# A change to a kernel

A Trainium2 kernel in raw Bass. Each change is traced through the code before it is run; then its result is given, and at the end why.

## The inputs

From the reference program:

~~~python
kernel_name = 'mk_adaln_d1_jaxref_r8_0240f4'
_drawn_inputs = setup_inputs
def setup_inputs(seed: int=0):
    np.random.seed(seed)
    _w = jnp.asarray
    def _L0_attn_setup():
        import jax, jax.numpy as jnp
        import numpy as np
        N_LAYER = 12
        N_HEAD = 16
        N_EMBD = 128
        key = jax.random.key(seed)
        k0, k1, k2 = jax.random.split(key, 3)
        B, T, C = (4, 256, N_EMBD)
        inputs_embeds = jax.random.normal(k0, (B, T, C), dtype=jnp.float32)
        Wqkv = jax.random.normal(k1, (N_LAYER, 3 * C, C), dtype=jnp.float32) * 0.0002
        bqkv = jnp.zeros((N_LAYER, 3 * C), dtype=jnp.float32)
        Wproj = jax.random.normal(k2, (N_LAYER, C, C), dtype=jnp.float32) * 0.0002
        bproj = jnp.zeros((N_LAYER, C), dtype=jnp.float32)
        return {'inputs_embeds': inputs_embeds, 'Wqkv': Wqkv, 'bqkv': bqkv, 'Wproj': Wproj, 'bproj': bproj}
    _L0_attn_in = _L0_attn_setup()
    def _L0_ffn_setup():
        import jax, jax.numpy as jnp
        import numpy as np
        TOP_K = 2
        EPS = 1e-09
        key = jax.random.key(seed)
        ks = jax.random.split(key, 6)
        B, T, D, H, E = (4, 256, 128, 256, 8)
        x = jax.random.normal(ks[0], (B, T, D), dtype=jnp.float32)
        Wg = jax.random.normal(ks[1], (E, D), dtype=jnp.float32) * 0.02
        W1 = jax.random.normal(ks[2], (E, 2 * H, D), dtype=jnp.float32) * 0.02
        b1 = jax.random.normal(ks[3], (E, 2 * H), dtype=jnp.float32) * 0.02
        Wo = jax.random.normal(ks[4], (D, H), dtype=jnp.float32) * 0.02
        bo = jax.random.normal(ks[5], (D,), dtype=jnp.float32) * 0.02
        return {'x': x, 'Wg': Wg, 'W1': W1, 'b1': b1, 'Wo': Wo, 'bo': bo}
    _L0_ffn_in = _L0_ffn_setup()
    _L0_c = _w((lambda *s: np.random.randn(*s).astype(np.float32) * 0.05)(8, 128))
    _L0_wmod = _w((lambda *s: np.random.randn(*s).astype(np.float32) * 0.05)(128, 6 * 128) * 128 ** (-0.5))
    _d = {'L0_attn_inputs_embeds': _L0_attn_in['inputs_embeds'], 'L0_attn_Wqkv': _L0_attn_in['Wqkv'], 'L0_attn_bqkv': _L0_attn_in['bqkv'], 'L0_attn_Wproj': _L0_attn_in['Wproj'], 'L0_attn_bproj': _L0_attn_in['bproj'], 'L0_ffn_Wg': _L0_ffn_in['Wg'], 'L0_ffn_W1': _L0_ffn_in['W1'], 'L0_ffn_b1': _L0_ffn_in['b1'], 'L0_ffn_Wo': _L0_ffn_in['Wo'], 'L0_ffn_bo': _L0_ffn_in['bo'], 'L0_c': _L0_c, 'L0_wmod': _L0_wmod}
    _x0 = _d['L0_attn_inputs_embeds']
    _d['L0_attn_inputs_embeds'] = jax.random.normal(jax.random.fold_in(jax.random.key(seed), 1), (8, 256, 128), dtype=_x0.dtype)
    del _x0
    return _d
def setup_inputs(seed=0):
    import zlib
    import numpy as np
    out = dict(_drawn_inputs(seed))
    spreads = {'L0_attn_bqkv': (0.0, 0.8), 'L0_attn_bproj': (0.0, 0.1)}
    factors = {'L0_attn_Wqkv': 8.0,
     'L0_attn_Wproj': 8.0,
     'L0_ffn_Wg': 8.0,
     'L0_ffn_W1': 8.0,
     'L0_ffn_b1': 23.559,
     'L0_ffn_Wo': 8.0,
     'L0_ffn_bo': 26.937}
    for name, (base, spread) in spreads.items():
        noise = np.random.default_rng([zlib.crc32(name.encode()), seed]).standard_normal(out[name].shape)
        drawn = base * np.exp(spread * noise) if base else spread * noise
        out[name] = jnp.asarray(drawn.astype(out[name].dtype))
    for name, factor in factors.items():
        out[name] = (out[name] * factor).astype(out[name].dtype)
    return out
~~~

## The kernel

This version passes the check below. Parts that the changes do not touch are left out, as marked.

~~~python
from contextlib import ExitStack
import numpy as np
import concourse.bass as bass
from concourse import mybir
P = 128
ALU = mybir.AluOpType
ACT = mybir.ActivationFunctionType
AX = mybir.AxisListType
F32 = mybir.dt.float32
F32R = mybir.dt.float32r
LN_EPS = 1e-5
TOPK_EPS = 1e-9
N_HEAD = 16
MIN_GATE = 0.25
def adaln_attention_moe(nc, x, w_layer, b_kv, wg_t, w1_t, b1_t, wo_t, bo_row, c_t, wmod, consts, sel, out):
    NTOK, C = x.shape
    L = w_layer.shape[0]
    E = wg_t.shape[1]
    H1 = w1_t.shape[2]
    HID = H1 // 2
    NJ = HID // P
    B = c_t.shape[1]
    NT = NTOK // P
    TPB = NT // B
    NP = B // 2
    TPP = 2 * TPB
    CH = TPP * P
    assert C == P and CH == 512 and NJ == 2 and L % 2 == 0 and L > 2
    with ExitStack() as ctx:
        def sb(name, shape, dt=F32):
            return ctx.enter_context(nc.sbuf_tensor(name, shape, dt))
        def sem(name):
            return ctx.enter_context(nc.semaphore(name))
        def f32(ap):
            return ap.bitcast(F32)
        bank = ctx.enter_context(nc.psum_tensor("bank", [P, NP, 512], F32))
        half = ctx.enter_context(nc.psum_tensor("half", [P, NP, 512], F32))
        spread_banks, out_bank, back_bank = half[:, 0:2], half[:, 2, :], half[:, 3, :]
        last_out, last_back = (half[:, 2, :], half[:, 0, :]), (half[:, 3, :], half[:, 1, :])
        FRONT, REAR = range(0, NP // 2), range(NP // 2, NP)
# ... lines 41 to 46 left out
        x_sb = sb("x_sb", [P, NT, P])
        c_sb = sb("c_sb", [P, B])
# ... lines 49 to 56 left out
        WCOLS = 4 * P
        w_raw = sb("w_raw", [P, 2, WCOLS + 2])
        bkv_raw = sb("bkv_raw", [P, 2, 2 * P])
        w_hi = sb("w_hi", [P, 2, WCOLS], F32R)
        w_lo = sb("w_lo", [P, 2, WCOLS], F32R)
        bkv = sb("bkv", [P, 2, 2 * P])
        inv_c, b_one = sb("inv_c", [P, 2]), sb("b_one", [P, 2])
        b_mean = sb("b_mean", [P, 2, 2])
        sig_c = sb("sig_c", [P, B])
        silu_c = sb("silu_c", [P, B])
# ... lines 67 to 73 left out
        rstd = sb("rstd", [P, NT])
        mean_rstd = sb("mean_rstd", [P, NT])
        shift = sb("shift", [P, NT])
# ... lines 77 to 100 left out
        comb_r = sb("comb_r", [P, NT, E], F32R)
        comb_t = sb("comb_t", [2 * E, NTOK], F32R)
        kv_flat = kv[:].rearrange("p q b n -> p (q b n)")
        x_flat = x_sb[:].rearrange("p t c -> p (t c)")
        sig = kv_flat[:, 0:2 * CH].rearrange("p (s c) -> p s c", s=2)
        ff_t = kv_flat[:, 2 * CH:3 * CH]
        g = x_flat[:, 0:NJ * CH].rearrange("p (j c) -> p j c", j=NJ)
        acc = gv[:].rearrange("p q n -> p (q n)").rearrange("p (j c) -> p j c", j=NJ)
        gm = [m[:].rearrange("p t c -> p (t c)")[:, k * CH * NJ:(k + 1) * CH * NJ]
              .rearrange("p (j c) -> p j c", j=NJ) for m in (w, w_t) for k in range(2)]
        names = """w_in bkv_in w_ready out_ready out_stored consts_built rstd_done mean_rstd_done shift_done
            w_split w1_round w1_ready mv_done eps_done small_in sel_ready w1_in t_ready gm_ready wo_done
            acc_step mv2_done eps2_done rstd2_done shift2_done h_hi_ready h_split_rear w_done wt_mm
            mod_copied gram_mm t_hi_ready wt_copied gram_copied kv_done q_done kv_ready q_ready gv_done
            gv_ready m_done m_ready s_done s_hi_ready s_ready t_done wmod_in silu_done mod_mm const_in
            tg_t_ready tg_mm tg_ready attn_mm z2_dve z2_act h_mm h_ready logit_mm comb_mm sig_ready b_done
            g_ready a_done cb_done ff_ready back_done h_split comb_split comb_copied c_in silu_sig t_made
            t_grown below_top gate_exp mod_step stats_done x1_ready stats2_done logit_copied gate_step""".split()
        S = {n: sem(n) for n in names}
        block = ctx.enter_context(nc.Block())
        def count(layer, p):
            return layer * NP + (p + 1)
        def first_chunk(n):
            return isinstance(n, int) and n == 0
        def chunk(n, size):
            return slice(n * size, (n + 1) * size) if isinstance(n, int) else bass.ds(n * size, size)
        x_in = [sem(f"x_in{p}") for p in range(NP)]
        @block.sync
        def _(sp):
            def load_x(p):
                sp.dma_start(x_sb[:, p * TPP:(p + 1) * TPP, :],
                             x[p * CH:(p + 1) * CH].rearrange("(t p) c -> p t c", p=P)).then_inc(x_in[p], 16)
            def load_layer(layer, slot):
                sp.dma_start(w_raw[:, slot, :], w_layer[layer]).then_inc(S["w_in"], 16)
                sp.dma_start(bkv_raw[:, slot, :], b_kv[layer].partition_broadcast(P)).then_inc(S["bkv_in"], 16)
            load_x(0)
            load_x(1)
            load_layer(0, 0)
            load_x(2)
            load_x(3)
            sp.wait_ge(S["w_in"], 16)
            sp.wait_ge(S["bkv_in"], 16)
            load_layer(1, 1)
            with sp.Fori(0, L // 2 - 1) as i:
                for slot in range(2):
                    prepared = sp.snap(i * 2 + (slot + 1))
                    landed = sp.snap(i * 32 + 16 * (slot + 2))
                    sp.wait_ge(x_in[0], 16)
                    sp.wait_ge(S["w_ready"], prepared)
                    sp.wait_ge(S["w_in"], landed)
                    sp.wait_ge(S["bkv_in"], landed)
                    load_layer(i * 2 + (slot + 2), slot)
            out_v = out.rearrange("(n t p) c -> n p t c", t=TPP, p=P)
            for n in range(NP - 1):
                sp.wait_ge(S["out_ready"], n + 1)
                sp.dma_start(out_v[n], x1[:, n * TPP:(n + 1) * TPP, :]).then_inc(S["out_stored"], 16)
            for b in range(2):
                sp.wait_ge(S["out_ready"], NP + b)
                tiles = slice((NP - 1) * TPP + b * TPB, (NP - 1) * TPP + (b + 1) * TPB)
                sp.dma_start(out_v[NP - 1][:, b * TPB:(b + 1) * TPB, :], x1[:, tiles, :]
                             ).then_inc(S["out_stored"], 16)
            sp.wait_ge(S["out_stored"], 16 * (NP + 1))
        @block.gpsimd
        def _(pool):
            nc.gpsimd.memset(neg_half[:], -0.5)
            nc.gpsimd.memset(inv_c[:], 1.0 / P).then_inc(S["consts_built"], 1)
            pool.wait_ge(S["consts_built"], 1)
            def make_rstd(p, mv_sem, eps_sem, rstd_sem):
                tiles = slice(p * TPP, (p + 1) * TPP)
                pool.wait_ge(S[mv_sem], (p + 1) * TPP)
                nc.gpsimd.tensor_scalar(var_eps[:, tiles], mean_var[:, tiles, 1], LN_EPS, None,
                                        ALU.add).then_inc(S[eps_sem], 1)
                pool.wait_ge(S[eps_sem], p + 1)
                nc.gpsimd.tensor_tensor(rstd[:, tiles], var_eps[:, tiles], neg_half[:, 0:TPP],
                                        ALU.pow).then_inc(S[rstd_sem], 1)
            def make_shift(p):
                tiles = slice(p * TPP, (p + 1) * TPP)
                pool.wait_ge(S["rstd_done"], p + 1)
                nc.gpsimd.tensor_tensor(mean_rstd[:, tiles], mean_var[:, tiles, 0], rstd[:, tiles],
                                        ALU.mult).then_inc(S["mean_rstd_done"], 1)
                pool.wait_ge(S["mean_rstd_done"], p + 1)
                nc.gpsimd.tensor_scalar(shift[:, tiles], mean_rstd[:, tiles], -1.0, 1.0,
                                        ALU.mult, ALU.add).then_inc(S["shift_done"], 1)
            def prepare(layer, slot, expert=None):
                pool.wait_ge(S["w_in"], layer * 16 + 16)
                pool.wait_ge(S["bkv_in"], layer * 16 + 16)
                nc.gpsimd.tensor_tensor(b_mean[:, slot, :], w_raw[:, slot, WCOLS:WCOLS + 2], inv_c[:], ALU.mult)
                nc.gpsimd.tensor_scalar(bkv[:, slot, :], bkv_raw[:, slot, :], 1.0 / P, None, ALU.mult)
                nc.gpsimd.tensor_copy(w_hi[:, slot, :], w_raw[:, slot, 0:WCOLS]).then_inc(S["w_split"], 1)
                pool.wait_ge(S["w_split"], layer + 1)
                nc.gpsimd.tensor_tensor(w_lo[:, slot, :], w_raw[:, slot, 0:WCOLS], f32(w_hi[:, slot, :]),
                                        ALU.subtract).then_inc(S["w_ready"], 1)
                if expert is not None:
                    of = bass.ds(expert, 1)
                    nc.gpsimd.tensor_copy(w1_hi[:, of, :], w1_sb[:, of, :]).then_inc(S["w1_round"], 1)
                    pool.wait_ge(S["w1_round"], expert + 1)
                    nc.gpsimd.tensor_tensor(b_one[:], inv_c[:], inv_c[:], ALU.mult)
                    nc.gpsimd.tensor_tensor(w1_lo[:, of, :], w1_sb[:, of, :], f32(w1_hi[:, of, :]),
                                            ALU.subtract).then_inc(S["w1_ready"], 1)
            make_rstd(0, "mv_done", "eps_done", "rstd_done")
            make_shift(0)
            make_rstd(1, "mv_done", "eps_done", "rstd_done")
            make_shift(1)
            prepare(0, 0)
            for p in REAR:
                make_rstd(p, "mv_done", "eps_done", "rstd_done")
                make_shift(p)
            prepare(1, 1)
            pool.wait_ge(S["small_in"], 80)
            nc.gpsimd.tensor_copy(sel_r[:], sel_raw[:].rearrange("k (e p) -> k e p", e=E)
                                  ).then_inc(S["sel_ready"], 1)
            pool.wait_ge(S["w1_in"], 16)
            with pool.Fori(0, E // 2) as i:
                for slot in range(2):
                    pool.wait_ge(S["t_ready"], (i * 2 + (slot + 2)) * NP)
                    prepare(i * 2 + (slot + 2), slot, expert=i * 2 + slot)
            for layer in range(E + 2, L):
                pool.wait_ge(S["t_ready"], layer * NP)
                prepare(layer, layer % 2)
            def add_expert(n, e):
                pool.wait_ge(S["gm_ready"], n * E + (e + 1))
                if e == 1:
                    if not first_chunk(n):
                        pool.wait_ge(S["wo_done"], n)
                    nc.gpsimd.tensor_tensor(acc, gm[0], gm[1], ALU.add).then_inc(S["acc_step"], 1)
                else:
                    pool.wait_ge(S["acc_step"], n * (E - 1) + (e - 1))
                    nc.gpsimd.tensor_tensor(acc, acc, gm[e % 4], ALU.add).then_inc(S["acc_step"], 1)
            def minus_mean(p):
                make_rstd(p, "mv2_done", "eps2_done", "rstd2_done")
                tiles = slice(p * TPP, (p + 1) * TPP)
                pool.wait_ge(S["rstd2_done"], p + 1)
                nc.gpsimd.tensor_tensor(mean_rstd[:, tiles], mean_var[:, tiles, 0], rstd[:, tiles],
                                        ALU.mult).then_inc(S["mean_rstd_done"], 1)
                pool.wait_ge(S["mean_rstd_done"], NP + (p + 1))
                nc.gpsimd.tensor_scalar(shift[:, tiles], mean_rstd[:, tiles], -1.0, None,
                                        ALU.mult).then_inc(S["shift2_done"], 1)
            def rest_h(p):
                pool.wait_ge(S["h_hi_ready"], p + 1)
                toks = slice(p * CH, (p + 1) * CH)
                nc.gpsimd.tensor_tensor(h_lo[:, toks], h_t[:, toks], f32(h_hi[:, toks]),
                                        ALU.subtract).then_inc(S["h_split_rear"], 1)
            for p in FRONT:
                minus_mean(p)
# ... lines 245 to 255 left out
            def chunk_tail(n):
                for e in range(3, E):
                    add_expert(n, e)
            def next_head(n):
                for e in range(1, 3):
                    add_expert(n, e)
# ... lines 262 to 267 left out
        @block.tensor
        def _(pe):
            def split_mm(dst, a_hi, a_lo, b_hi, b_lo):
                nc.tensor.matmul(dst, a_hi, b_hi, start=True, stop=False)
                nc.tensor.matmul(dst, a_hi, b_lo, start=False, stop=False)
                return nc.tensor.matmul(dst, a_lo, b_hi, start=False, stop=True)
            def turn_tiles(dst, tiles):
                for t, tile in enumerate(tiles):
                    last = nc.tensor.transpose(dst[:, t * P:(t + 1) * P], tile, ident)
                return last
            def moments(pairs):
                for p in pairs:
                    pe.wait_ge(S["w_done"], (p + 1) * TPP)
                    turn_tiles(bank[:, p], [w[:, p * TPP + t, :] for t in range(TPP)]).then_inc(S["wt_mm"], 1)
                    if p == 0:
                        pe.wait_ge(S["mod_copied"], 1)
                    for b in range(2):
                        for t in range(TPB):
                            tile = w[:, p * TPP + b * TPB + t, :]
                            last = nc.tensor.matmul(half[:, p, b * P:(b + 1) * P], tile, tile,
                                                    start=(t == 0), stop=(t == TPB - 1))
                    last.then_inc(S["gram_mm"], 1)
            WQ, WKV, WP = slice(0, P), slice(P, 3 * P), slice(3 * P, 4 * P)
            def make_kvq(pairs, layer, slot, first=False):
                if pairs is FRONT:
                    pe.wait_ge(S["w_ready"], layer + 1)
                for p in pairs:
                    pe.wait_ge(S["t_hi_ready"], count(layer, p))
                    if first:
                        pe.wait_ge(S["wt_copied"], p + 1)
                        pe.wait_ge(S["gram_copied"], p + 1)
                    outs = [bank[:, p, b * 2 * P:(b + 1) * 2 * P] for b in range(2)]
                    for b in range(2):
                        hi = t_hi[:, p, b * P:(b + 1) * P]
                        nc.tensor.matmul(outs[b], hi, w_hi[:, slot, WKV], start=(b == 0), stop=False,
                                         skip_group_check=True)
                        nc.tensor.matmul(outs[b], hi, w_lo[:, slot, WKV], start=False, stop=False,
                                         skip_group_check=True)
                    q = half[:, p, 0:2 * P]
                    nc.tensor.matmul(q, w_hi[:, slot, WQ], t_hi[:, p, :], start=True, stop=False)
                    nc.tensor.matmul(q, w_lo[:, slot, WQ], t_hi[:, p, :], start=False, stop=False)
                    pe.wait_ge(S["t_ready"], count(layer, p))
                    for b in range(2):
                        last = nc.tensor.matmul(outs[b], t_lo[:, p, b * P:(b + 1) * P], w_hi[:, slot, WKV],
                                                start=False, stop=(b == 1), skip_group_check=True)
                    last.then_inc(S["kv_done"], 1)
                    nc.tensor.matmul(q, w_hi[:, slot, WQ], t_lo[:, p, :], start=False,
                                     stop=True).then_inc(S["q_done"], 1)
            def make_gv(pairs, layer):
                for p in pairs:
                    pe.wait_ge(S["kv_ready"], count(layer, p))
                    pe.wait_ge(S["q_ready"], count(layer, p))
                    for b in range(2):
                        last = nc.tensor.matmul(half[:, p, (2 + b) * P:(3 + b) * P], gram[:, 2 * p + b, :],
                                                kv[:, p, b, P:2 * P], start=True, stop=True)
                    last.then_inc(S["gv_done"], 1)
            def make_m(pairs, layer):
                for p in pairs:
                    pe.wait_ge(S["gv_ready"], count(layer, p))
                    for b in range(2):
                        last = nc.tensor.matmul(bank[:, p, b * P:(b + 1) * P], kv[:, p, b, 0:P],
                                                gv[:, p, b * P:(b + 1) * P], start=True, stop=True)
                    last.then_inc(S["m_done"], 1)
            def make_s(pairs, layer):
                for p in pairs:
                    pe.wait_ge(S["m_ready"], count(layer, p))
                    for b in range(2):
                        tb = slice(b * P, (b + 1) * P)
                        last = nc.tensor.matmul(bank[:, p, (2 + b) * P:(3 + b) * P], m_heads[:, p, tb],
                                                q_t[:, p, tb], start=True, stop=True)
                    last.then_inc(S["s_done"], 1)
            def make_t(pairs, layer, slot):
                for p in pairs:
                    pe.wait_ge(S["s_hi_ready"], count(layer, p))
                    grown = half[:, p, 0:2 * P]
                    nc.tensor.matmul(grown, w_hi[:, slot, WP], s_hi[:, p, :], start=True, stop=False)
                    nc.tensor.matmul(grown, w_lo[:, slot, WP], s_hi[:, p, :], start=False, stop=False)
                    pe.wait_ge(S["s_ready"], count(layer, p))
                    nc.tensor.matmul(grown, w_hi[:, slot, WP], s_lo[:, p, :], start=False,
                                     stop=True).then_inc(S["t_done"], 1)
# ... lines 348 to 355 left out
                make_gv(REAR, layer)
                make_t(FRONT, layer, slot)
                make_m(REAR, layer)
            pe.wait_ge(S["wmod_in"], 16)
            pe.wait_ge(S["silu_done"], 1)
            for j in range(6):
                last = nc.tensor.matmul(half[:, 0, j * B:(j + 1) * B], wmod_sb[:, j * P:(j + 1) * P], silu_c[:],
                                        start=True, stop=True)
            last.then_inc(S["mod_mm"], 1)
            pe.wait_ge(S["const_in"], 16)
            moments(FRONT)
            make_kvq(FRONT, 0, 0, first=True)
            make_gv(FRONT, 0)
            make_m(FRONT, 0)
            moments(REAR)
            make_s(FRONT, 0)
            make_kvq(REAR, 0, 0, first=True)
            make_t(FRONT, 0, 0)
            make_gv(REAR, 0)
            make_m(REAR, 0)
            with pe.Fori(0, L // 2 - 1) as i:
                for slot in (1, 0):
                    layer_step(i * 2 + (2 - slot), slot)
            layer_step(L - 1, 1)
            def turn_gain(pairs):
                for p in pairs:
                    pe.wait_ge(S["tg_t_ready"], p + 1)
                    turn_tiles(half[:, p], [tg_t[:, 2 * p + b, :] for b in range(2)]).then_inc(S["tg_mm"], 1)
            def attend(pairs):
                for p in pairs:
                    pe.wait_ge(S["tg_ready"], p + 1)
                    for t in range(TPP):
                        last = nc.tensor.matmul(half[:, p, t * P:(t + 1) * P], w_t[:, p * TPP + t, :],
                                                tg[:, 2 * p + t // TPB, :], start=True, stop=True)
                    last.then_inc(S["attn_mm"], 1)
            def turn_z(p):
                if p == 1:
                    pe.wait_ge(S["z2_dve"], TPP)
                else:
                    pe.wait_ge(S["z2_act"], TPP * (1 if p == 0 else p))
                turn_tiles(half[:, p], [z[:, p * TPP + t, :] for t in range(TPP)]).then_inc(S["h_mm"], 1)
            def logits(p):
                pe.wait_ge(S["h_ready"], 2 * (p + 1))
                for t in range(TPP):
                    tile = p * TPP + t
                    last = nc.tensor.matmul(half[:, p, t * E:(t + 1) * E], h_t[:, tile * P:(tile + 1) * P],
                                            wg_sb[:], start=True, stop=True)
                last.then_inc(S["logit_mm"], 1)
            def turn_weights(pairs):
                for p in pairs:
                    turn_tiles(half[0:2 * E, p], [comb[:, p * TPP + t, :] for t in range(TPP)]
                               ).then_inc(S["comb_mm"], 1)
# ... lines 408 to 421 left out
            def spread(n, e):
                nc.tensor.matmul(spread_banks[:, e % 2, :], sel_r[:, e, :], comb_t[:, chunk(n, CH)],
                                 start=True, stop=True).then_inc(S["cb_done"], 1)
            def project(n):
                pe.wait_ge(S["acc_step"], n * (E - 1) + (E - 1))
                for j in range(NJ):
                    nc.tensor.matmul(out_bank, wo_sb[:, j, :], acc[:, j, :], start=(j == 0), stop=False)
                nc.tensor.matmul(out_bank, bo_sb[:], f32(comb_t[:, chunk(n, CH)]), start=False,
                                 stop=True).then_inc(S["wo_done"], 1)
            def back(n):
                pe.wait_ge(S["ff_ready"], n * 2 + 2)
                turn_tiles(back_bank, [ff_t[:, t * P:(t + 1) * P] for t in range(TPP)]
                           ).then_inc(S["back_done"], 1)
# ... lines 435 to 474 left out
            for e in range(3, E):
                hidden(1, e)
                spread(1, e)
                if e == 5:
                    pe.wait_ge(S["comb_split"], 2)
                    pe.wait_ge(S["out_ready"], 1)
                    turn_weights(REAR)
            pe.wait_ge(S["h_split_rear"], 2)
            pe.wait_ge(S["comb_copied"], NP)
            for e in range(2):
# ... lines 485 to 504 left out
            n = NP - 1
            pe.wait_ge(S["acc_step"], n * (E - 1) + (E - 2))
            pe.wait_ge(S["gm_ready"], n * E + (E - 1))
            for b in range(2):
# ... lines 509 to 525 left out
        def _(act):
            act.dma_start(c_sb[:], c_t).then_inc(S["c_in"], 16)
            act.dma_start(wmod_sb[:], wmod).then_inc(S["wmod_in"], 16)
            act.dma_start(const_sb[:], consts).then_inc(S["const_in"], 16)
            act.wait_ge(S["c_in"], 16)
            nc.scalar.activation(sig_c[:], c_sb[:], ACT.Sigmoid).then_inc(S["silu_sig"], 1)
            act.dma_start(wg_sb[:], wg_t).then_inc(S["small_in"], 16)
            act.dma_start(b1_sb[:], b1_t).then_inc(S["small_in"], 16)
            act.dma_start(wo_sb[:], wo_t).then_inc(S["small_in"], 16)
            act.dma_start(bo_sb[:], bo_row.partition_broadcast(2 * E)).then_inc(S["small_in"], 16)
            act.dma_start(sel_raw[:], sel).then_inc(S["small_in"], 16)
            act.dma_start(w1_sb[:], w1_t.rearrange("e c h -> c e h")).then_inc(S["w1_in"], 16)
            def tokens(pairs):
                for p in pairs:
                    act.wait_ge(S["shift_done"], p + 1)
                    for t in range(p * TPP, (p + 1) * TPP):
                        nc.scalar.activation(w[:, t, :], x_sb[:, t, :], ACT.Identity, bias=shift[:, t:t + 1],
                                             scale=rstd[:, t:t + 1]).then_inc(S["w_done"], 1)
            def copy_wt(pairs):
                for p in pairs:
                    act.wait_ge(S["wt_mm"], p + 1)
                    nc.scalar.activation(w_t[:, p * TPP:(p + 1) * TPP, :],
                                         bank[:, p, :].rearrange("p (t c) -> p t c", t=TPP),
                                         ACT.Copy).then_inc(S["wt_copied"], 1)
            def first_t_hi(pairs):
                for p in pairs:
                    act.wait_ge(S["t_made"], 2 * (p + 1))
                    nc.scalar.activation(t_hi[:, p, :], t_whole[:, p, :], ACT.Copy).then_inc(S["t_hi_ready"], 1)
            def copy_q(pairs, layer, slot):
                for p in pairs:
                    act.wait_ge(S["q_done"], count(layer, p))
                    nc.scalar.activation(q_t[:, p, :], half[:, p, 0:2 * P], ACT.Identity,
                                         bias=b_mean[:, slot, 0:1]).then_inc(S["q_ready"], 1)
            def copy_gv(pairs, layer):
                for p in pairs:
                    act.wait_ge(S["gv_done"], count(layer, p))
                    nc.scalar.activation(gv[:, p, :], half[:, p, 2 * P:4 * P], ACT.Copy).then_inc(S["gv_ready"], 1)
            def round_s(pairs, layer):
                for p in pairs:
                    act.wait_ge(S["s_done"], count(layer, p))
                    nc.scalar.activation(s_hi[:, p, :], bank[:, p, 2 * P:4 * P],
                                         ACT.Copy).then_inc(S["s_hi_ready"], 1)
            def round_t(pairs, layer):
                for p in pairs:
                    act.wait_ge(S["t_grown"], count(layer, p))
                    nc.scalar.activation(t_hi[:, p, :], t_whole[:, p, :], ACT.Copy).then_inc(S["t_hi_ready"], 1)
            def normalise(p):
                act.wait_ge(S["shift2_done"], p + 1)
                for t in range(p * TPP, (p + 1) * TPP):
                    nc.scalar.activation(z[:, t, :], x1[:, t, :], ACT.Identity, bias=shift[:, t:t + 1],
                                         scale=rstd[:, t:t + 1]).then_inc(S["z2_act"], 1)
            def gain_t(pairs):
                for p in pairs:
                    act.wait_ge(S["t_grown"], count(L - 1, p))
                    for b in range(2 * p, 2 * p + 2):
                        last = nc.scalar.activation(tg_t[:, b, :], t_first[:, b, :], ACT.Copy,
                                                    scale=gates[:, 0, b:b + 1])
                    last.then_inc(S["tg_t_ready"], 1)
            def layer_step(layer, slot, last=False):
                copy_q(FRONT, layer, slot)
                round_s(REAR, layer - 1)
                copy_gv(FRONT, layer)
                round_t(REAR, layer - 1)
                copy_q(REAR, layer, slot)
                round_s(FRONT, layer)
                copy_gv(REAR, layer)
                if not last:
                    round_t(FRONT, layer)
            tokens(FRONT)
            first_t_hi(FRONT)
            copy_wt(FRONT)
            copy_q(FRONT, 0, 0)
            copy_gv(FRONT, 0)
            tokens(REAR)
            first_t_hi(REAR)
            copy_wt(REAR)
            round_s(FRONT, 0)
            copy_q(REAR, 0, 0)
            round_t(FRONT, 0)
            copy_gv(REAR, 0)
            with act.Fori(0, L // 2 - 1) as i:
                for slot in (1, 0):
                    layer_step(i * 2 + (2 - slot), slot)
            layer_step(L - 1, 1, last=True)
            def copy_gain(pairs):
                for p in pairs:
                    act.wait_ge(S["tg_mm"], p + 1)
                    nc.scalar.activation(tg[:, 2 * p:2 * p + 2, :],
                                         half[:, p, 0:2 * P].rearrange("p (b c) -> p b c", b=2),
                                         ACT.Copy).then_inc(S["tg_ready"], 1)
            def modulate(p):
                act.wait_ge(S["h_mm"], p + 1)
                for b in range(2):
                    i_b = 2 * p + b
                    toks = slice(i_b * TPB * P, (i_b + 1) * TPB * P)
                    nc.scalar.activation(h_t[:, toks], half[:, p, b * TPB * P:(b + 1) * TPB * P], ACT.Identity,
                                         bias=mod[:, 3, i_b:i_b + 1],
                                         scale=one_cb[:, i_b:i_b + 1]).then_inc(S["h_ready"], 1)
                act.wait_ge(S["h_ready"], 2 * (p + 1))
                nc.scalar.activation(h_hi[:, p * CH:(p + 1) * CH], h_t[:, p * CH:(p + 1) * CH],
                                     ACT.Copy).then_inc(S["h_hi_ready"], 1)
            def exponentials(k, pairs):
                tiles = slice(pairs[0] * TPP, (pairs[-1] + 1) * TPP)
                act.wait_ge(S["below_top"], k + 1)
                nc.scalar.activation(work[:, 1, tiles], work[:, 0, tiles], ACT.Exp).then_inc(S["gate_exp"], 1)
            def sigmoids(n, e):
                for j in range(NJ):
                    u = e * NJ + j
                    slot = u % 2
                    act.wait_ge(S["b_done"], n * (E * NJ) + (u + 1))
                    if not (first_chunk(n) and u < 2):
                        act.wait_ge(S["g_ready"], n * (E * NJ) + (u - 1))
                    nc.scalar.activation(sig[:, slot, :], bank[:, 2 * slot, :], ACT.Sigmoid,
                                         bias=b1_sb[:, e, NJ + j:NJ + j + 1]).then_inc(S["sig_ready"], 1)
            def gate_out(n):
                act.wait_ge(S["wo_done"], n + 1)
                for b in range(2):
                    batch = n * 2 + b
                    col = gates[:, 1, batch:batch + 1] if isinstance(n, int) else gates[:, 1, bass.ds(batch, 1)]
                    nc.scalar.activation(ff_t[:, b * TPB * P:(b + 1) * TPB * P],
                                         out_bank[:, b * TPB * P:(b + 1) * TPB * P], ACT.Identity,
                                         scale=col).then_inc(S["ff_ready"], 1)
            gain_t(FRONT)
            round_s(REAR, L - 1)
# ... lines 650 to 682 left out
                    sigmoids(i + 1, e)
                gate_out(i)
                sigmoids(i + 1, 2)
            for e in range(3, E):
                sigmoids(NP - 1, e)
            for b in range(2):
                act.wait_ge(S["wo_done"], NP + b)
                batch = 2 * (NP - 1) + b
                nc.scalar.activation(ff_t[:, b * 2 * P:(b + 1) * 2 * P], last_out[b][:, 0:2 * P], ACT.Identity,
                                     scale=gates[:, 1, batch:batch + 1]).then_inc(S["ff_ready"], 1)
        @block.vector
        def _(dve):
            dve.wait_ge(S["c_in"], 16)
            dve.wait_ge(S["silu_sig"], 1)
            nc.vector.tensor_tensor(silu_c[:], c_sb[:], sig_c[:], ALU.mult).then_inc(S["silu_done"], 1)
            def statistics(src, p, stats_sem, mv_sem):
                for t in range(p * TPP, (p + 1) * TPP):
                    nc.vector.bn_stats(stats[:, t, :], src[:, t, :]).then_inc(S[stats_sem], 1)
                for t in range(p * TPP, (p + 1) * TPP):
                    dve.wait_ge(S[stats_sem], t + 1)
                    nc.vector.bn_aggr(mean_var[:, t, :], stats[:, t, :]).then_inc(S[mv_sem], 1)
            def modulation():
                dve.wait_ge(S["mod_mm"], 1)
                nc.vector.tensor_copy(mod[:], half[:, 0, 0:6 * B].rearrange("p (j b) -> p j b", b=B)
                                      ).then_inc(S["mod_copied"], 1)
                dve.wait_ge(S["mod_copied"], 1)
                nc.vector.tensor_scalar(one_ca[:], mod[:, 1, :], 1.0, None, ALU.add).then_inc(S["mod_step"], 1)
                nc.vector.tensor_scalar(sa_mean[:], mod[:, 0, :], 1.0 / P, None, ALU.mult).then_inc(S["mod_step"], 1)
                nc.vector.tensor_scalar(one_cb[:], mod[:, 4, :], 1.0, None, ALU.add)
                g2 = mod[:, 2:6:3, :]
                nc.vector.tensor_scalar(sign2[:], g2, 0.0, -0.5, ALU.is_ge, ALU.add)
                nc.vector.tensor_scalar(negated[:], g2, -1.0, None, ALU.mult).then_inc(S["mod_step"], 1)
                dve.wait_ge(S["mod_step"], 3)
                nc.vector.tensor_tensor(size2[:], g2, negated[:], ALU.max).then_inc(S["mod_step"], 1)
                dve.wait_ge(S["mod_step"], 4)
                nc.vector.tensor_scalar(negated[:], size2[:], MIN_GATE, 2.0, ALU.max,
                                        ALU.mult).then_inc(S["mod_step"], 1)
                dve.wait_ge(S["mod_step"], 5)
                nc.vector.tensor_tensor(gates[:], sign2[:], negated[:], ALU.mult)
            def first_t(pairs):
                for b in range(2 * pairs[0], 2 * pairs[-1] + 2):
                    nc.vector.tensor_scalar(t_first[:, b, :], center, one_ca[:, b:b + 1], sa_mean[:, b:b + 1],
                                            ALU.mult, ALU.add).then_inc(S["t_made"], 1)
            def copy_gram(pairs):
                for p in pairs:
                    dve.wait_ge(S["gram_mm"], p + 1)
                    nc.vector.tensor_copy(gram[:, 2 * p:2 * p + 2, :],
                                          half[:, p, 0:2 * P].rearrange("p (b c) -> p b c", b=2)
                                          ).then_inc(S["gram_copied"], 1)
            def first_t_lo(pairs):
                for p in pairs:
                    dve.wait_ge(S["t_hi_ready"], p + 1)
                    nc.vector.tensor_tensor(t_lo[:, p, :], t_whole[:, p, :], f32(t_hi[:, p, :]),
                                            ALU.subtract).then_inc(S["t_ready"], 1)
            mask_pair = head_mask[:, None, :].broadcast_to([P, 2, P])
            def copy_kv(pairs, layer, slot):
                bias = bkv[:, slot, None, :].broadcast_to([P, 2, 2 * P])
                if pairs is FRONT:
                    dve.wait_ge(S["w_ready"], layer + 1)
                for p in pairs:
                    dve.wait_ge(S["kv_done"], count(layer, p))
                    nc.vector.tensor_tensor(kv[:, p], bank[:, p, :].rearrange("p (b n) -> p b n", b=2), bias,
                                            ALU.add).then_inc(S["kv_ready"], 1)
            def mask_m(pairs, layer):
                for p in pairs:
                    dve.wait_ge(S["m_done"], count(layer, p))
                    nc.vector.tensor_tensor(m_heads[:, p, :].rearrange("p (b n) -> p b n", b=2),
                                            bank[:, p, 0:2 * P].rearrange("p (b n) -> p b n", b=2), mask_pair,
                                            ALU.mult).then_inc(S["m_ready"], 1)
            def rest_s(pairs, layer):
                for p in pairs:
                    dve.wait_ge(S["s_hi_ready"], count(layer, p))
                    nc.vector.tensor_tensor(s_lo[:, p, :], bank[:, p, 2 * P:4 * P], f32(s_hi[:, p, :]),
                                            ALU.subtract).then_inc(S["s_ready"], 1)
            def grow_t(pairs, layer, slot):
                for p in pairs:
                    dve.wait_ge(S["t_done"], count(layer, p))
                    nc.vector.scalar_tensor_tensor(out=t_whole[:, p, :], in0=half[:, p, 0:2 * P],
                                                   scalar=b_mean[:, slot, 1:2], in1=t_whole[:, p, :],
                                                   op0=ALU.add, op1=ALU.add).then_inc(S["t_grown"], 1)
            def rest_t(pairs, layer):
                for p in pairs:
                    dve.wait_ge(S["t_hi_ready"], count(layer, p) + NP)
                    nc.vector.tensor_tensor(t_lo[:, p, :], t_whole[:, p, :], f32(t_hi[:, p, :]),
                                            ALU.subtract).then_inc(S["t_ready"], 1)
            def layer_step(layer, slot, last=False):
                copy_kv(FRONT, layer, slot)
                rest_s(REAR, layer - 1)
                grow_t(REAR, layer - 1, 1 - slot)
                rest_t(REAR, layer - 1)
                mask_m(FRONT, layer)
                copy_kv(REAR, layer, slot)
                rest_s(FRONT, layer)
                grow_t(FRONT, layer, slot)
                if not last:
                    rest_t(FRONT, layer)
                mask_m(REAR, layer)
            dve.wait_ge(x_in[0], 16)
            statistics(x_sb, 0, "stats_done", "mv_done")
            dve.wait_ge(x_in[1], 16)
            statistics(x_sb, 1, "stats_done", "mv_done")
            modulation()
            dve.wait_ge(S["const_in"], 16)
            first_t(FRONT)
            copy_gram([0])
            first_t_lo([0])
            copy_gram([1])
            first_t_lo([1])
            copy_kv(FRONT, 0, 0)
            dve.wait_ge(x_in[2], 16)
            statistics(x_sb, 2, "stats_done", "mv_done")
            mask_m(FRONT, 0)
            dve.wait_ge(x_in[3], 16)
            statistics(x_sb, 3, "stats_done", "mv_done")
            first_t(REAR)
            rest_s(FRONT, 0)
            copy_gram(REAR)
            first_t_lo(REAR)
            copy_kv(REAR, 0, 0)
            grow_t(FRONT, 0, 0)
            rest_t(FRONT, 0)
            mask_m(REAR, 0)
            with dve.Fori(0, L // 2 - 1) as i:
                for slot in (1, 0):
                    layer_step(i * 2 + (2 - slot), slot)
            layer_step(L - 1, 1, last=True)
            rest_s(REAR, L - 1)
            def new_tokens(p):
                dve.wait_ge(S["attn_mm"], p + 1)
                nc.vector.tensor_tensor(x1[:, p * TPP:(p + 1) * TPP, :],
                                        half[:, p, :].rearrange("p (t c) -> p t c", t=TPP),
                                        x_sb[:, p * TPP:(p + 1) * TPP, :], ALU.add).then_inc(S["x1_ready"], 1)
                dve.wait_ge(S["x1_ready"], p + 1)
                statistics(x1, p, "stats2_done", "mv2_done")
            def normalise(p):
                dve.wait_ge(S["rstd2_done"], p + 1)
                for t in range(p * TPP, (p + 1) * TPP):
                    nc.vector.tensor_scalar(z[:, t, :], x1[:, t, :], mean_var[:, t, 0:1], rstd[:, t:t + 1],
                                            ALU.subtract, ALU.mult).then_inc(S["z2_dve"], 1)
            def rest_h(p):
                dve.wait_ge(S["h_hi_ready"], p + 1)
                toks = slice(p * CH, (p + 1) * CH)
                nc.vector.tensor_tensor(h_lo[:, toks], h_t[:, toks], f32(h_hi[:, toks]),
                                        ALU.subtract).then_inc(S["h_split"], 1)
            def copy_logits(p):
                dve.wait_ge(S["logit_mm"], p + 1)
                nc.vector.tensor_copy(score[:, p * TPP:(p + 1) * TPP, :],
                                      half[:, p, 0:TPP * E].rearrange("p (t e) -> p t e", e=E)
                                      ).then_inc(S["logit_copied"], 1)
            step = [0]
            def done(ins):
                step[0] += 1
                ins.then_inc(S["gate_step"], 1)
                dve.wait_ge(S["gate_step"], step[0])
            class Router:
                def __init__(self, pairs):
                    self.pairs = pairs
                    self.tiles = slice(pairs[0] * TPP, (pairs[-1] + 1) * TPP)
                    self.shape = [P, len(pairs) * TPP, E]
                    self.top, self.total, self.place, self.second, self.two, self.inv = (
                        small[:, k, self.tiles] for k in range(6))
                    self.below, self.score, self.is1, self.is2, self.rest = (
                        work[:, k, self.tiles] for k in range(5))
                    self.logit = score[:, self.tiles]
                    self.ranks = rank[:, None, :].broadcast_to(self.shape)
                def spread(self, column):
                    return column[:, :, None].broadcast_to(self.shape)
                def first_place(self, below, where):
                    done(nc.vector.scalar_tensor_tensor(out=where, in0=below, scalar=0.0, in1=self.ranks,
                                                        op0=ALU.is_ge, op1=ALU.mult))
                    done(nc.vector.tensor_reduce(self.place, where, AX.X, ALU.max))
                    done(nc.vector.tensor_tensor(where, where, self.spread(self.place), ALU.is_equal))
                def find_first(self):
                    dve.wait_ge(S["logit_copied"], self.pairs[-1] + 1)
                    done(nc.vector.tensor_reduce(self.top, self.logit, AX.X, ALU.max))
                    nc.vector.tensor_tensor(self.below, self.logit, self.spread(self.top),
                                            ALU.subtract).then_inc(S["below_top"], 1)
                    dve.wait_ge(S["below_top"], 1 if self.pairs is FRONT else 2)
                    self.first_place(self.below, self.is1)
                def find_second(self):
                    done(nc.vector.scalar_tensor_tensor(out=self.rest, in0=self.is1, scalar=-3e38,
                                                        in1=self.logit, op0=ALU.mult, op1=ALU.add))
                    done(nc.vector.tensor_reduce(self.second, self.rest, AX.X, ALU.max))
                    done(nc.vector.tensor_tensor(self.rest, self.rest, self.spread(self.second), ALU.subtract))
                    self.first_place(self.rest, self.is2)
                def weigh(self, k):
# ... lines 869 to 879 left out
                    nc.vector.tensor_tensor(comb[:, self.tiles, E:2 * E], self.is1, f32(comb_r[:, self.tiles]),
                                            ALU.subtract).then_inc(S["comb_split"], 1)
            def copy_weights(pairs):
                for p in pairs:
                    dve.wait_ge(S["comb_mm"], p + 1)
                    nc.vector.tensor_copy(comb_t[:, p * CH:(p + 1) * CH], half[0:2 * E, p, :]
                                          ).then_inc(S["comb_copied"], 1)
# ... lines 887 to 905 left out
            def finish(n):
                dve.wait_ge(S["back_done"], n + 1)
                tiles = chunk(n, TPP)
                nc.vector.tensor_tensor(x1[:, tiles, :], back_bank.rearrange("p (t c) -> p t c", t=TPP),
                                        x1[:, tiles, :], ALU.add).then_inc(S["out_ready"], 1)
# ... lines 911 to 964 left out
def kernel(L0_attn_inputs_embeds, L0_attn_Wqkv, L0_attn_bqkv, L0_attn_Wproj, L0_attn_bproj, L0_ffn_Wg, L0_ffn_W1,
# ... lines 966 to 990 left out
    args = [nc.dram_tensor(name, a.shape, mybir.dt.from_np(a.dtype), kind="ExternalInput").ap()
            for name, a in arrays.items()]
    out = nc.dram_tensor("out", arrays["x"].shape, F32, kind="ExternalOutput").ap()
# ... lines 994 to 997 left out
~~~

## The check

Each version is built for the chip and then run in the instruction-level simulator with its race detector on. The run must end, and the outputs must be finite and agree with the reference within bounds. A version can fail by a data race, a semaphore race, a deadlock, NaN or inf, wrong values, a read of memory that it has not written, or a refusal by the build. The simulator fills memory that was never written with NaN and refuses most reads of bytes that still belong to an earlier tile.

## Change 1, to the kernel above

~~~diff
--- before.py
+++ after.py
@@ -110,7 +110,7 @@
               .rearrange("p (j c) -> p j c", j=NJ) for m in (w, w_t) for k in range(2)]
         names = """w_in bkv_in w_ready out_ready out_stored consts_built rstd_done mean_rstd_done shift_done
             w_split w1_round w1_ready mv_done eps_done small_in sel_ready w1_in t_ready gm_ready wo_done
-            acc_step mv2_done eps2_done rstd2_done shift2_done h_hi_ready h_split_rear w_done wt_mm
+            acc_step mv2_done eps2_done rstd2_done shift2_done h_hi_ready h_split_rear w_act w_dve bias_ready wt_mm
             mod_copied gram_mm t_hi_ready wt_copied gram_copied kv_done q_done kv_ready q_ready gv_done
             gv_ready m_done m_ready s_done s_hi_ready s_ready t_done wmod_in silu_done mod_mm const_in
             tg_t_ready tg_mm tg_ready attn_mm z2_dve z2_act h_mm h_ready logit_mm comb_mm sig_ready b_done
@@ -141,6 +141,7 @@
             sp.wait_ge(S["w_in"], 16)
             sp.wait_ge(S["bkv_in"], 16)
             load_layer(1, 1)
+            sp.wait_ge(S["bias_ready"], 1)
             with sp.Fori(0, L // 2 - 1) as i:
                 for slot in range(2):
                     prepared = sp.snap(i * 2 + (slot + 1))
@@ -181,15 +182,17 @@
                 pool.wait_ge(S["mean_rstd_done"], p + 1)
                 nc.gpsimd.tensor_scalar(shift[:, tiles], mean_rstd[:, tiles], -1.0, 1.0,
                                         ALU.mult, ALU.add).then_inc(S["shift_done"], 1)
+            def low_weights(layer, slot):
+                pool.wait_ge(S["w_split"], layer + 1)
+                nc.gpsimd.tensor_tensor(w_lo[:, slot, :], w_raw[:, slot, 0:WCOLS], f32(w_hi[:, slot, :]),
+                                        ALU.subtract).then_inc(S["w_ready"], 1)
             def prepare(layer, slot, expert=None):
                 pool.wait_ge(S["w_in"], layer * 16 + 16)
                 pool.wait_ge(S["bkv_in"], layer * 16 + 16)
                 nc.gpsimd.tensor_tensor(b_mean[:, slot, :], w_raw[:, slot, WCOLS:WCOLS + 2], inv_c[:], ALU.mult)
                 nc.gpsimd.tensor_scalar(bkv[:, slot, :], bkv_raw[:, slot, :], 1.0 / P, None, ALU.mult)
                 nc.gpsimd.tensor_copy(w_hi[:, slot, :], w_raw[:, slot, 0:WCOLS]).then_inc(S["w_split"], 1)
-                pool.wait_ge(S["w_split"], layer + 1)
-                nc.gpsimd.tensor_tensor(w_lo[:, slot, :], w_raw[:, slot, 0:WCOLS], f32(w_hi[:, slot, :]),
-                                        ALU.subtract).then_inc(S["w_ready"], 1)
+                low_weights(layer, slot)
                 if expert is not None:
                     of = bass.ds(expert, 1)
                     nc.gpsimd.tensor_copy(w1_hi[:, of, :], w1_sb[:, of, :]).then_inc(S["w1_round"], 1)
@@ -201,7 +204,7 @@
             make_shift(0)
             make_rstd(1, "mv_done", "eps_done", "rstd_done")
             make_shift(1)
-            prepare(0, 0)
+            low_weights(0, 0)
             for p in REAR:
                 make_rstd(p, "mv_done", "eps_done", "rstd_done")
                 make_shift(p)
@@ -277,7 +280,7 @@
                 return last
             def moments(pairs):
                 for p in pairs:
-                    pe.wait_ge(S["w_done"], (p + 1) * TPP)
+                    pe.wait_ge(S["w_dve" if p % 2 else "w_act"], (p // 2 + 1) * TPP)
                     turn_tiles(bank[:, p], [w[:, p * TPP + t, :] for t in range(TPP)]).then_inc(S["wt_mm"], 1)
                     if p == 0:
                         pe.wait_ge(S["mod_copied"], 1)
@@ -365,9 +368,10 @@
             pe.wait_ge(S["const_in"], 16)
             moments(FRONT)
             make_kvq(FRONT, 0, 0, first=True)
+            moments([2])
             make_gv(FRONT, 0)
+            moments([3])
             make_m(FRONT, 0)
-            moments(REAR)
             make_s(FRONT, 0)
             make_kvq(REAR, 0, 0, first=True)
             make_t(FRONT, 0, 0)
@@ -535,12 +539,11 @@
             act.dma_start(bo_sb[:], bo_row.partition_broadcast(2 * E)).then_inc(S["small_in"], 16)
             act.dma_start(sel_raw[:], sel).then_inc(S["small_in"], 16)
             act.dma_start(w1_sb[:], w1_t.rearrange("e c h -> c e h")).then_inc(S["w1_in"], 16)
-            def tokens(pairs):
-                for p in pairs:
-                    act.wait_ge(S["shift_done"], p + 1)
-                    for t in range(p * TPP, (p + 1) * TPP):
-                        nc.scalar.activation(w[:, t, :], x_sb[:, t, :], ACT.Identity, bias=shift[:, t:t + 1],
-                                             scale=rstd[:, t:t + 1]).then_inc(S["w_done"], 1)
+            def tokens(p):
+                act.wait_ge(S["shift_done"], p + 1)
+                for t in range(p * TPP, (p + 1) * TPP):
+                    nc.scalar.activation(w[:, t, :], x_sb[:, t, :], ACT.Identity, bias=shift[:, t:t + 1],
+                                         scale=rstd[:, t:t + 1]).then_inc(S["w_act"], 1)
             def copy_wt(pairs):
                 for p in pairs:
                     act.wait_ge(S["wt_mm"], p + 1)
@@ -591,12 +594,17 @@
                 copy_gv(REAR, layer)
                 if not last:
                     round_t(FRONT, layer)
-            tokens(FRONT)
-            first_t_hi(FRONT)
-            copy_wt(FRONT)
+            tokens(0)
+            act.wait_ge(S["w_in"], 16)
+            nc.scalar.activation(w_hi[:, 0, :], w_raw[:, 0, 0:WCOLS], ACT.Copy).then_inc(S["w_split"], 1)
+            first_t_hi([0])
+            copy_wt([0])
+            first_t_hi([1])
+            copy_wt([1])
+            tokens(2)
+            act.wait_ge(S["bias_ready"], 1)
             copy_q(FRONT, 0, 0)
             copy_gv(FRONT, 0)
-            tokens(REAR)
             first_t_hi(REAR)
             copy_wt(REAR)
             round_s(FRONT, 0)
@@ -692,9 +700,6 @@
                                      scale=gates[:, 1, batch:batch + 1]).then_inc(S["ff_ready"], 1)
         @block.vector
         def _(dve):
-            dve.wait_ge(S["c_in"], 16)
-            dve.wait_ge(S["silu_sig"], 1)
-            nc.vector.tensor_tensor(silu_c[:], c_sb[:], sig_c[:], ALU.mult).then_inc(S["silu_done"], 1)
             def statistics(src, p, stats_sem, mv_sem):
                 for t in range(p * TPP, (p + 1) * TPP):
                     nc.vector.bn_stats(stats[:, t, :], src[:, t, :]).then_inc(S[stats_sem], 1)
@@ -777,24 +782,40 @@
                 if not last:
                     rest_t(FRONT, layer)
                 mask_m(REAR, layer)
+            def tokens(p):
+                dve.wait_ge(S["shift_done"], p + 1)
+                for t in range(p * TPP, (p + 1) * TPP):
+                    nc.vector.tensor_scalar(w[:, t, :], x_sb[:, t, :], rstd[:, t:t + 1], shift[:, t:t + 1],
+                                            ALU.mult, ALU.add).then_inc(S["w_dve"], 1)
             dve.wait_ge(x_in[0], 16)
             statistics(x_sb, 0, "stats_done", "mv_done")
+            dve.wait_ge(S["c_in"], 16)
+            dve.wait_ge(S["silu_sig"], 1)
+            nc.vector.tensor_tensor(silu_c[:], c_sb[:], sig_c[:], ALU.mult).then_inc(S["silu_done"], 1)
             dve.wait_ge(x_in[1], 16)
             statistics(x_sb, 1, "stats_done", "mv_done")
             modulation()
+            tokens(1)
             dve.wait_ge(S["const_in"], 16)
             first_t(FRONT)
+            dve.wait_ge(S["w_in"], 16)
+            dve.wait_ge(S["bkv_in"], 16)
+            nc.vector.tensor_scalar(b_mean[:, 0, :], w_raw[:, 0, WCOLS:WCOLS + 2], 1.0 / P, None, ALU.mult)
+            nc.vector.tensor_scalar(bkv[:, 0, :], bkv_raw[:, 0, :], 1.0 / P, None,
+                                    ALU.mult).then_inc(S["bias_ready"], 1)
+            dve.wait_ge(x_in[2], 16)
+            statistics(x_sb, 2, "stats_done", "mv_done")
             copy_gram([0])
             first_t_lo([0])
             copy_gram([1])
             first_t_lo([1])
-            copy_kv(FRONT, 0, 0)
-            dve.wait_ge(x_in[2], 16)
-            statistics(x_sb, 2, "stats_done", "mv_done")
-            mask_m(FRONT, 0)
             dve.wait_ge(x_in[3], 16)
             statistics(x_sb, 3, "stats_done", "mv_done")
+            dve.wait_ge(S["bias_ready"], 1)
+            copy_kv(FRONT, 0, 0)
             first_t(REAR)
+            tokens(3)
+            mask_m(FRONT, 0)
             rest_s(FRONT, 0)
             copy_gram(REAR)
             first_t_lo(REAR)
~~~

### Trace

**Step 1. The hunks in order.**
- Names: `w_done` goes; `w_act`, `w_dve`, `bias_ready` arrive.
- SP: a wait on `bias_ready` before the loop that reuses the `w_raw` and `bkv_raw` slots.
- Pool: `low_weights` is split out of `prepare`. For layer 0 only `low_weights(0, 0)` stays there.
- PE: `moments` waits on `w_act` for even p and `w_dve` for odd p. `moments(REAR)` becomes `moments([2])` before `make_gv(FRONT, 0)` and `moments([3])` after it.
- ACT: `tokens` takes one pair and covers 0 and 2. A rounding copy writes `w_hi[:, 0]`. The prologue is reordered and waits on `bias_ready`.
- DVE: the silu product moves behind `statistics(0)`. `tokens` covers 1 and 3. DVE writes `b_mean[:, 0]` and `bkv[:, 0]`. Statistics of pairs 2 and 3 move earlier.

**Step 2. Names and semaphore count.** The list counts 84 names; with four `x_in` there are 88, below the 256 that the Trainium skill's overview gives per core. Every printed use of `w_done` is replaced. Lines 435 to 474 and others are left out, but the changes do not touch them.

**Step 3. Can `w_split` be met by the wrong increment?** It now has two incrementers. Pool waits `w_split >= 1` in `low_weights(0, 0)`. Pool's own first increment is in `prepare(1, 1)`, which comes later in Pool's program, so only ACT's copy can supply the 1. The wait for 2 follows Pool's own increment, issued after the 1 was seen. Each value has one source.

**Step 4. `w_hi`, `w_lo` and `w_raw` of slot 0.** ACT waits `w_in >= 16` and then copies. SP issues `load_layer(1, 1)` only after seeing 16 on both semaphores, so the 16 cannot be made of parts of two DMAs. Pool no longer waits on `w_in` for layer 0, but ACT did, and Pool waits on ACT. PE waits `w_ready >= 1`, which comes after `w_lo` and, through `w_split`, after `w_hi`. The copy to F32R is the same form as `round_t`, and `w_lo` subtracts the rounded value actually stored, so the pair still sums to the raw weight.

**Step 5. Does SP overwrite slot 0 while someone reads it?** At i = 0, slot 0: `prepared` = 1, `landed` = 32, then layer 2 lands in slot 0. The readers of the old bytes are ACT and Pool (covered by `w_ready`) and DVE (`b_mean`, then `bkv`). SP waits `bias_ready >= 1`. That increment sits on the second DVE instruction, so is the first covered? The Trainium skill's tensor-engine page calls the VectorE queue strict FIFO, and `modulation` relies on the same shape: `sign2` carries no increment, `negated` behind it does. The `b_mean` read is covered. At slot 1, `prepared` = 2 comes from `prepare(1, 1)`, still all Pool; the last trip is as before.

**Step 6. Readers of `b_mean` and `bkv` in slot 0.**
- ACT `copy_q(FRONT, 0, 0)` reads `b_mean` after `act.wait_ge(S["bias_ready"], 1)`.
- DVE `copy_kv(FRONT, 0, 0)` reads `bkv` after its own wait on `bias_ready`, so the same-engine read-after-write has a semaphore.
- `grow_t(FRONT, 0, 0)` comes later still.
- Pool rewrites both in `prepare(2, 0)` after `t_ready >= 8`. The eighth increment is the `t_lo` of layer 1, pair 3, which follows every layer-0 `q_ready`, `kv_ready` and `grow_t`.

The removed Pool waits on `w_in` and `bkv_in` reappear on DVE before its reads.

**Step 7. `moments` counts.** Threshold `(p // 2 + 1) * TPP` with TPP = 4:
- p = 0: `w_act` 4.
- p = 1: `w_dve` 4.
- p = 2: `w_act` 8.
- p = 3: `w_dve` 8.

ACT emits four increments each for pairs 0 and 2, DVE four each for 1 and 3, so each threshold marks exactly the pair read. `wt_mm` and `gram_mm` are still incremented in order 0, 1, 2, 3.

**Step 8. DVE `tokens` operands.** The form is x·rstd + shift, with shift = 1 − mean·rstd: the same value as the activation's. Both scalars are `[P, 1]` fp32 SBUF operands, and `shift_done >= p + 1` follows `rstd_done` on Pool. `minus_mean` rewrites `rstd` and `shift` only after `mv2_done`, which DVE increments long after its own `tokens`; ACT's reads precede `w_act`, on which everything through attention depends.

**Step 9. Is there a waiting cycle in the new prologue?** Following each engine:
- - DVE: `statistics(0)`, silu (needs ACT's early sigmoid), `statistics(1)`, `modulation` (needs `mod_mm`, hence silu and `wmod_in`), `tokens(1)` (Pool's second shift, which stands before `low_weights`), `first_t`, biases, `statistics(2)`, `copy_gram([0])`.
- Pool: `low_weights(0, 0)` needs ACT's `w_hi` copy, which needs only `shift_done` 1 and the DMA. Then pairs 2 and 3 follow DVE's statistics.
- PE: `moments(FRONT)`, then `make_kvq` pair 0 needs `t_hi_ready` 1, `wt_copied` 1, `gram_copied` 1, `t_ready` 1. ACT gives `first_t_hi([0])`, `copy_wt([0])`; DVE gives `copy_gram([0])`, `first_t_lo([0])`. Pair 1 is alike, with ACT's pieces standing before `tokens(2)`.
- `moments([2])` needs ACT `tokens(2)`, which needs `shift_done` 3, which needs `statistics(2)`, done before `copy_gram`. ACT does this before `copy_q`, so PE reaches `make_gv`.
- `make_gv(FRONT)` needs `copy_kv` (DVE, after `statistics(3)`) and `copy_q`.
- `moments([3])` needs DVE `tokens(3)`, which needs `shift_done` 4 and stands before `mask_m`. Had `mask_m` stood first there would be a cycle, since `m_done` follows `moments([3])`; the order is `tokens(3)`, `mask_m`.
- `make_m` needs `copy_gv`, which ACT does right after `copy_q`.
- Then `first_t_hi(REAR)` has `t_made` 8 from `first_t(REAR)`, ahead of `mask_m`. `make_s` precedes ACT `round_s`, and DVE `rest_s` precedes `copy_gram(REAR)`, which `make_kvq(REAR)` awaits.

SP's new wait blocks the loads of layer 2 onward and the stores behind them, all x loads being issued already. The chain runs out without a loop.

**Step 10. PSUM banks under the new overlap.** Each `bank[:, p]` and `half[:, p]` is one 2 KiB bank.
- `moments([2])` and `moments([3])` write banks of pairs 2 and 3 for the first time; ACT and DVE are then reading pairs 0 and 1.
- `make_gv(FRONT)` writes `half[:, p]` after `q_ready`.
- `make_m(FRONT)` writes `bank[:, p]` after the `kv_ready` already waited.
- `make_kvq(REAR)` waits `wt_copied` and `gram_copied` at 3 and 4, incremented in order.

No two engines share a bank unordered.

**Step 11. Moved silu.** `silu_c` is still written before `silu_done`, on which PE waits; `c_in` and `silu_sig` waits moved with it.

**Step 12. Weighing.** No fault follows from the printed lines. The riskiest new access is DVE's read of `w_raw` and `bkv_raw` slot 0 against SP's reload, closed by `sp.wait_ge(S["bias_ready"], 1)`. Next is the DVE order around `tokens(3)`, which avoids a cycle with `mask_m`. The forecast is a pass.

Verdict before the run: it passes the check (chance of passing: 91 in 100).

### Result

The version passed the check.

## Why change 1 passed

A near version failed with a data race:

~~~text
RaceCondition: Single-core race (core 0)
WRITE(w_raw) without proper synchronization with prior op READ(w_raw) which is DVE instruction #35, but this WRITE is only synchronized with DVE instructions through #17. The current op is SDMA packets on HWDGE queue of SP (qSPDynamicHW) engines 0,1,2,3,4,5,6,7,8,9,10,11,12,13,14,15 (#8 on engine 0).
[cut]
~~~

From that version to this one:

~~~diff
--- before.py
+++ after.py
@@ -142,4 +142,5 @@
             sp.wait_ge(S["bkv_in"], 16)
             load_layer(1, 1)
+            sp.wait_ge(S["bias_ready"], 1)
             with sp.Fori(0, L // 2 - 1) as i:
                 for slot in range(2):
~~~

The easiest place to break is slot 0 of `w_raw`. Before the change, the printed readers of those bytes in `prepare(0, 0)` were all on Pool, ahead of `w_ready`, which SP awaits before reloading. The change gives `b_mean[:, 0, :]` and `bkv[:, 0, :]` to DVE, and `w_ready` no longer covers those reads.

`sp.wait_ge(S["bias_ready"], 1)` restores the cover.

The near version differs only by lacking it. Counting DVE instructions from 1: statistics of pair 0 are 1 to 8, the silu product is 9, statistics of pair 1 are 10 to 17, `modulation` 18 to 26, `tokens(1)` 27 to 30, `first_t(FRONT)` 31 to 34. The `b_mean` read of `w_raw` is #35, the reader named. #17 is the last `mv_done` that Pool awaits before `low_weights(0, 0)` raises `w_ready`, so SP's other waits reach no further.

`bkv_raw`, read by the next DVE instruction and reloaded after `w_raw`, likely had the same gap; the message does not name it.

The rule comes from the message: a write must be synchronized with the prior read. The increment sits on the second DVE instruction; the Trainium skill calls that queue strict FIFO, and the run accepts it as covering #35.

On a chip. No chip run of this version is shown, and a pass in the simulator leaves that open.

The trace in hindsight. The forecast was right. Step 5 decided it: it named SP's reload of slot 0 against DVE's `b_mean` and `bkv` reads and closed it with `sp.wait_ge(S["bias_ready"], 1)`, the one line whose absence produced the race. No step states falsehoods here. Recounted: 84 names, 88 with `x_in`; `moments` thresholds 4, 4, 8, 8; `t_ready` at 8 before `prepare(2, 0)`.

Step 5 left a doubt, arguing from FIFO and from `modulation` that one increment covers the instruction before it; the pass settles this for the checker. The pass also settles, for the simulator, the cycle followed in step 9 and the banks of step 10. Step 2 passes over left-out lines; the build shows no stray `w_done` there.

To carry over. When reads of a DMA-reloaded buffer move to another engine, check that some wait ahead of the reload covers the new reader; a semaphore raised by the old reader's engine may reach only that new engine's earlier instructions.
